# A change to a kernel

A Trainium2 kernel in raw Bass. Each change is traced through the code before it is run; then its result is given, and at the end why.

## The inputs

From the reference program:

~~~python
kernel_name = 'mk_metaformer_d2_conv_nchw256_r2_0f2673'
~~~

The reference program's inputs, by name, type and shape:

~~~text
x: float32 [2, 128, 48, 48]
L0_conv_qkv_w: float32 [384]
L0_conv_qkv_b: float32 [384]
L0_conv_out_w: float32 [128, 128]
L0_conv_pos_table: float32 [225, 8]
L0_ffn_router_w: float32 [8, 128]
L0_ffn_w1: float32 [8, 128, 128]
L0_ffn_b1: float32 [8, 128]
L0_ffn_w2: float32 [8, 128, 128]
L0_ffn_b2: float32 [8, 128]
L1_conv_W1: float32 [1, 1, 9, 1, 1]
L1_conv_W2: float32 [32, 1, 9, 9]
L1_conv_conv1_w: float32 [32, 128]
L1_conv_conv1_b: float32 [32]
L1_conv_conv2_w: float32 [128, 32]
L1_conv_conv2_b: float32 [128]
L1_conv_gn1_g: float32 [32]
L1_conv_gn1_b: float32 [32]
L1_conv_gnm_g: float32 [32]
L1_conv_gnm_b: float32 [32]
L1_conv_gn2_g: float32 [128]
L1_conv_gn2_b: float32 [128]
L1_ffn_gate_w: float32 [128, 16]
L1_ffn_gate_b: float32 [16]
L1_ffn_w1: float32 [16, 128, 256]
L1_ffn_w2: float32 [16, 128, 256]
L1_ffn_w3: float32 [16, 256, 128]
~~~

## The kernel

This version passes the check below. Parts that the changes do not touch are left out, as marked.

~~~python
import concourse.bass as bass
from concourse import mybir
from contextlib import ExitStack
def metaformer_program(nc, x_tok, params, consts, pos_bias, out_wT, conv1_wT, conv2_wT, w2_rows, w1_conv,
                       router_wT, gate_wT, gate_b, moe0_w1, moe0_w2, moe0_b1, moe0_b2, moe1_w12, moe1_w3, out):
    fp32 = mybir.dt.float32
    i32 = mybir.dt.int32
    ALU = mybir.AluOpType
    ACT = mybir.ActivationFunctionType
    AX = mybir.AxisListType.X
    ds = bass.ds
    P = 128
    NB = 2
    IMG = 48
    NT = IMG * IMG
    TT = NT // P
    HEADS, HD, WS, WK = 8, 16, 4, 8
# ... lines 18 to 22 left out
    GRID = NW + 1
    GROW = GRID * Q
    TG = 3
    NG = TT // TG
    EX = (8, 16)
    RING = 4
    GW = 1
    BITS = 4
    J = -(-((2 * NT + (P - 1) * EX[1]) // P) // RING) * RING
    WORDS = J // RING
# ... lines 33 to 39 stand in the diff
    HALF = NT // 4 // 2
    KX, KA = 9, 3
    names = {}
    ctx = ExitStack()
    with ctx:
        def sb(name, shape, dt=fp32):
            return ctx.enter_context(nc.sbuf_tensor(name, shape, dt))
        def S(name):
            if name not in names:
                names[name] = ctx.enter_context(nc.semaphore(name))
            return names[name]
        banks = [ctx.enter_context(nc.psum_tensor(f"bank{i}", [P, 512], fp32)) for i in range(8)]
        xs_dram = [nc.dram_tensor(f"sorted_x{b}", (J * P, P), fp32).ap() for b in range(NB)]
        ys_dram = [nc.dram_tensor(f"sorted_y{b}", (J * P, P), fp32).ap() for b in range(NB)]
        xv_dram = [nc.dram_tensor(f"windows{b}", (GRID * GROW, P), fp32).ap() for b in range(NB)]
        comb_dram = [nc.dram_tensor(f"combine{b}", (NG * ROWS, P), fp32).ap() for b in range(NB)]
        XT = [sb(f"residual{b}", [P, TT, P]) for b in range(NB)]
        TN = [sb(f"normed{b}", [P, TT, P]) for b in range(NB)]
        QY = [sb(f"qy{b}", [P, NT]) for b in range(NB)]
        big = sb("padded_or_w12", [P, EX[1] * 512 + 4 * RING * P])
        KG = [big[:, b * GRID * GROW:(b + 1) * GRID * GROW].rearrange("p (y n) -> p y n", n=GROW) for b in range(NB)]
        W = HW_ * KEYS
        o = NB * GRID * GROW
# ... lines 63 to 65 left out
        W12 = big[:, 0:EX[1] * 512].rearrange("p (e h) -> p e h", h=512)
        W3 = sb("w3", [P, EX[1], 2, P])
        n = EX[0] * P
        moe0 = sb("moe0_or_conv1", [P, 2 * n])
        W1E, W2E = (moe0[:, k * n:(k + 1) * n].rearrange("p (e c) -> p e c", c=P) for k in range(2))
        B1C = sb("moe0_b1", [P, EX[0]])
        B2D = sb("moe0_b2", [ROWS, DG])
        CM = [sb(f"chan_major{b}", [P, NT]) for b in range(NB)]
        o = 2 * HALF
        HC = [sb("conv_mid", [P, 2, HALF]), moe0[:, 0:o].rearrange("p (h n) -> p h n", n=HALF)]
# ... lines 76 to 82 stand in the diff
        PTB = gath[:, 8 * W:12 * W]
        PTS = [PTB[:, 2 * h * W:2 * (h + 1) * W].rearrange("p (n w m) -> p n w m", w=2, m=P) for h in range(2)]
        OS = [att2[:, (2 + h) * W:(3 + h) * W].rearrange("p (a h w q) -> p a h w q", a=2, h=2, q=Q) for h in range(2)]
        TOEP = sb("toeplitz", [P, KA * KX, P])
        CON = sb("consts", [P, 5 * P + HEADS // 2 + 2 + 32 + 7 * 32 + EMAX + J + TT + RING])
        IDN, TRI, ONE, G2, G8 = (CON[:, k * P:(k + 1) * P] for k in range(5))
# ... lines 89 to 106 left out
        RW = [sb("router_w", [P, EX[0]]), sb("gate_w", [P, EX[1]])]
        GB = sb("gate_b", [P, EX[1]])
        MXS = sb("score_max", [P, 2, HW_])
        RSM = sb("prob_sum", [P, 2, HW_])
        RRC = sb("prob_rsum", [P, 2, HW_])
        STT = [sb(f"ln_stats{b}", [P, TT, 6]) for b in range(NB)]
        LNV = sb("ln_values", [P, 6, TT])
        RT = sb("route", [P, 6, EMAX * TT])
        RS = sb("route_small", [P, 8, EMAX])
        RV = sb("route_rows", [P, 4, TT])
# ... lines 117 to 123 stand in the diff
        def carve(n, width):
            nonlocal o
            views = [att2[:, o + k * width:o + (k + 1) * width] for k in range(n)]
            o += n * width
            return views
        XTS, SG, HID = carve(2, P), carve(2, 256), carve(4, 256)
# ... lines 130 to 132 left out
        CMT = [a.rearrange("p (g n) -> p g n", n=P) for a in carve(NB, NG * P)]
        CMS = carve(1, 2 * P)[0]
        o = EX[1] * 512
        HB = [big[:, o + k * DG:o + (k + 1) * DG] for k in range(DRING)]
        XG, YG = ([big[:, o + (2 * k + h) * RING * P:o + (2 * k + h + 1) * RING * P].rearrange("p (r c) -> p r c", c=P)
                   for h in range(2)] for k in range(2))
        XS, YS = ([g[h][:, r, :] for h in range(2) for r in range(RING)] for g in (XG, YG))
        ZER = sb("zeros", [P, 512])
        GST = sb("gn_stats", [P, 6, 6])
        GVB = [sb(f"gn_values{b}", [P, 12]) for b in range(NB)]
        def of_step(a, wy, hf):
            return a[:, :].rearrange("p (r w h q) -> p r w h q", w=HW_, h=2, q=Q)[:, wy, :, hf, :]
        def attend(step, n):
            def at(k):
                b, s = divmod(n - k, STEPS)
                return (n - k, b, s // 2) if 0 <= b < NB else None
            step(n % 2, at)
        block = ctx.enter_context(nc.Block())
        def groups(kind, *where):
            return [(kind, *where, g) for g in range(NG)]
        def spread(first, last, pieces):
            marks = {}
            for n, *some in pieces:
                marks.setdefault(n, []).extend(some)
            assert all(first <= n < last for n in marks)
            for n in range(first, last):
                yield ("D", n)
                yield from marks.get(n, ())
        def every(start, step, pieces):
            return [(start + int(k * step), piece) for k, piece in enumerate(pieces)]
        def taps(b, first, last):
            return [("XT", b, m, min(m + 3, last)) for m in range(first, last, 3)]
# ... lines 165 to 170 stand in the diff
        order += spread(0, 4, [])
        order += [("RC", 0, 0), ("RE", 0, 0), ("RX", 0), *groups("YA", 1), ("LN", "LR", 0, 1)]
        order += spread(4, half + DLAG, [
            (7, ("SQ", "LR", 0, 1)), *every(10, 1, groups("RT", 0, 1)), *every(12, 4, groups("AN", "LR", 0, 1)),
            (17, ("RC", 0, 1)), (19, ("RE", 0, 1)), (33, ("RX", 1))])
        order += [("LN", "XL", 0)]
        order += spread(half + DLAG, DN + DLAG, [
            (55, ("SQ", "XL", 0)), *every(58, 1, groups("XG", 0)), *every(60, 3, groups("AN", "XL", 0)),
            (65, ("XC", 0)), (66, ("XCE", 0), ("GN", "XC", 0)), (69, ("GS", "XC", 0)), (71, ("GQ", "XC", 0)), (73, ("XCH", 0)),
            *every(75, 1, taps(0, 0, 54)), (93, ("GN", "XM", 0)), (95, ("GS", "XM", 0)), (97, ("GQ", "XM", 0)), (98, ("XMH", 0))])
        order += [("LN", "XL", 1), ("SQ", "XL", 1), *[("XU", 0, n) for n in range(8)], ("GN", "XU", 0), ("GS", "XU", 0), ("GQ", "XU", 0),
                  *groups("XUH", 0), *groups("XG", 1), ("XC", 1), ("XCE", 1), ("GN", "XC", 1), ("GS", "XC", 1), ("GQ", "XC", 1), ("XCH", 1),
                  *taps(1, 0, 9), *groups("XZ", 0), *groups("AN", "XL", 1), *taps(1, 9, 24),
                  *routing(1, 0), *taps(1, 24, 36), ("RC", 1, 0), ("RE", 1, 0), *taps(1, 36, 54), ("RS", 0),
                  ("GN", "XM", 1), ("GS", "XM", 1), ("GQ", "XM", 1), ("XMH", 1), *[("XU", 1, n) for n in range(8)],
                  ("GN", "XU", 1), ("GS", "XU", 1), ("GQ", "XU", 1), *groups("XUH", 1), *groups("XZ", 1),
                  *routing(1, 1), ("RC", 1, 1), ("RE", 1, 1), ("RS", 1),
                  *[("M", b) for b in range(NB)], *[("F", b) for b in range(NB)]]
        group_no = {ph: k for k, ph in enumerate(ph for ph in order if ph[0] in ("LNA", "YA", "RT", "XG", "XZ"))}
        lns = [ph[1:] for ph in order if ph[0] == "LN"]
        gns = [ph[1:] for ph in order if ph[0] == "GN"]
        normed_by = {"LNA": ("LNA",), "XG": ("XL",), "RT": ("LR",)}
# ... lines 193 to 196 left out
        def t_wait_all_read(eng, *ph):
            last = [group_no[(*ph, g)] for g in range(NG)]
# ... lines 199 to 202 left out
        def normed_group(pe, *ph):
            kind, *where, b, g = ph
            pe.wait_ge(S("ln_done"), lns.index((*normed_by[kind], *where, b)) * NG + g + 1)
            pe_group(pe, group_no[ph], [TN[b][:, g * TG + k, :] for k in range(TG)])
# ... lines 207 to 215 left out
        HBANK, YBANK, LBANK, XBANK = (2, 3), (4, 5), (7, 2), 6
        def gn_cols(ph):
            name, b = ph
            return banks[{"XC": C1, "XM": TAP, "XU": UP}[name][b][0]][:, DG:DG + 2]
# ... lines 220 to 224 left out
        def gather_part(t):
            return t // TG if t < TT - 1 else NG
        def run(**phases):
            for name, *where in order:
                if name in phases:
                    phases[name](*where)
        def tile_groups(eng, b, step, lag, experts=True):
            E = EX[1]
# ... lines 233 to 236 left out
            def group(q, h, w, first=False, last=False):
# ... lines 238 to 241 left out
                for r in range(RING if not last else lag):
                    def expert(k):
                        slot = r - k
                        bits = word["now"] if slot >= 0 else word["before"]
                        shift = BITS * (slot % RING)
# ... lines 247 to 261 left out
        def _(sp):
            for b in range(NB):
                sp.dma_start(XT[b][:, :, :], x_tok[b]).then_inc(S(f"x_in{b}"), 16)
# ... lines 265 to 273 left out
            sp.dma_start(W2E[:, :, :], moe0_w2).then_inc(S("moe0_in"), 16)
            sp.dma_start(B1C[:, :], moe0_b1).then_inc(S("moe0_in"), 16)
            sp.dma_start(B2D[:, :], moe0_b2).then_inc(S("moe0_in"), 16)
# ... lines 277 to 279 left out
            def windows_out(b):
                sp.wait_ge(S("ln_done"), (lns.index(("LNA", b)) + 1) * NG)
                two = grid(b)[0:NW].rearrange("(g two) x n c -> two g x n c", two=2)
                tn = TN[b][:, :, :].rearrange("p (g k) c -> p k g c", k=TG)
                for k, half, x0, p0, p1 in ((0, 0, 0, 0, P), (1, 0, 8, 0, P // 2), (1, 1, 0, P // 2, P), (2, 1, 4, 0, P)):
                    dst = two[half][:, x0:x0 + (p1 - p0) // Q].rearrange("g x n c -> (x n) g c")
                    sp.dma_start(dst, tn[p0:p1, k]).then_inc(S(f"window_rows{b}"), 16)
            def window_edges(b):
# ... lines 288 to 293 left out
                rows = xv_dram[b].rearrange("(y x a f) c -> y a x (f c)", y=GRID, x=GRID, a=WS)
                for a in range(WS):
                    sp.dma_start(rows[NW][a], rows[NW - 1][WS - 1]).then_inc(S(f"window_bottom{b}"), 16)
            def values(n):
                b, s = divmod(n, STEPS)
                row, hf = divmod(s, 2)
# ... lines 300 to 311 left out
                v = xs_dram[b].rearrange("(n r p) c -> n p r c", p=P, r=RING)
                for n in range(J // RING):
                    sp.dma_start(v[n], ZER[:, :].rearrange("p (r c) -> p r c", c=P)).then_inc(S(f"sorted_zero{b}"), 16)
            def combine_rows(b):
                sp.wait_ge(S("comb_out"), b + 1)
                sp.dma_start(comb_dram[b][0:P, :], CMS[:, 0:P]).then_inc(S(f"comb_stored{b}"), 16)
# ... lines 318 to 329 stand in the diff
                def load(q, h, b=b):
                    xs = xs_dram[b].rearrange("(q r p) c -> q p r c", p=P, r=RING)
                    if not isinstance(q, int) or q >= 2:
                        sp.wait_ge(S("x_transposed"), RING * (q - 1) + b * J)
                    elif b:
                        sp.wait_ge(S("x_transposed"), b * J)
                    sp.dma_start(XG[h], xs[ds(q, 1)].rearrange("o p r c -> p (o r) c")).then_inc(S(f"xs_in{h}"), 16)
# ... lines 337 to 356 left out
            for b in range(NB):
                windows_out(b)
            for b in range(NB):
                window_edges(b)
            for n in range(NB * STEPS):
                values(n)
            sp.wait_ge(S("attn_y"), NB * NW)
            sp.wait_ge(S("scores"), NB * STEPS)
# ... lines 365 to 375 stand in the diff
            moe(0)
            moe(1)
            for b in range(NB):
                for g in range(NG):
                    sp.wait_ge(S("out_ready"), b * NG + g + 1)
                    sp.dma_start(out[b, :, g * TG:(g + 1) * TG, :], XT[b][:, g * TG:(g + 1) * TG, :]).then_inc(S("out_stored"), 16)
            sp.wait_ge(S("out_stored"), 16 * NB * NG)
        @block.gpsimd
        def _(pool):
# ... lines 385 to 389 left out
            for a in range(KA):
                for r in range(4):
                    nc.gpsimd.tensor_tensor(TOEP[:, a * KX:(a + 1) * KX, 32 * r:32 * r + 32], I32.unsqueeze(1).broadcast_to([P, KX, 32]),
                                            W2R[:, 4 * a - r + 3, :].unsqueeze(2).broadcast_to([P, KX, 32]), ALU.mult)
            nc.gpsimd.tensor_scalar(BAND[:, :], DJ[:, 0:32], W1C[:, 1:2], None, ALU.mult).then_inc(S("band"), 1)
            for j in range(1, 7):
                nc.gpsimd.tensor_scalar(BND[:, :], DJ[:, 32 * j:32 * j + 32], W1C[:, j + 1:j + 2], None, ALU.mult).then_inc(S("band"), 1)
                pool.wait_ge(S("band"), 2 * j)
                nc.gpsimd.tensor_tensor(BAND[:, :], BAND[:, :], BND[:, :], ALU.add).then_inc(S("band"), 1)
                pool.wait_ge(S("band"), 2 * j + 1)
            for r in range(4):
                blk = TOEP[32 * r:32 * r + 32, KX + KX // 2, 32 * r:32 * r + 32]
                nc.gpsimd.tensor_tensor(blk, blk, BAND[32 * r:32 * r + 32, :], ALU.add).then_inc(S("toeplitz"), 1)
                pool.wait_ge(S("toeplitz"), r + 1)
            def queries(n, b, row):
                if n % STEPS == 0:
                    pool.wait_ge(S("q_ready"), NG * (b + 1))
# ... lines 407 to 409 left out
                nc.gpsimd.tensor_tensor(out_, of_step(QY[b], row, n % 2).unsqueeze(2).broadcast_to([P, HW_, HEADS // 2, Q]),
                                        HM.unsqueeze(1).unsqueeze(3).broadcast_to([P, HW_, HEADS // 2, Q]),
                                        ALU.mult).then_inc(S("qbd"), 1)
            def shift(n):
# ... lines 414 to 416 left out
                nc.gpsimd.tensor_tensor(sb_, sb_, MXS[:, hf, :].unsqueeze(2).broadcast_to([P, HW_, KEYS]), ALU.subtract).then_inc(S("shifted"), 1)
            def norm(n):
# ... lines 419 to 424 left out
                nc.gpsimd.tensor_tensor(pn, pe_, RRC[:, hf, :].unsqueeze(2).broadcast_to([P, HW_, KEYS]), ALU.mult).then_inc(S("probs"), 1)
            def att(hf, at):
# ... lines 427 to 432 left out
                    shift(at(0)[0])
                if at(-2):
                    queries(*at(-2))
            def add_normed(*ph):
                *ln, g = ph
# ... lines 438 to 453 stand in the diff
                pool.wait_ge(S(f"sorted_zero{b}"), 16 * (J // RING))
                for t in range(TT):
                    for k in range(2):
                        nc.gpsimd.indirect_dma_start(xs_dram[b], bass.IndirectOffsetOnAxis(ap=POS[b][:, k, t:t + 1], axis=0),
                                                     TN[b][:, t, :], None).then_inc(S(f"scattered{b}"), 16)
            def gather(b):
# ... lines 460 to 466 stand in the diff
                    for k in range(2):
# ... lines 468 to 474 stand in the diff
                hf = n % 2
                if n == 0:
                    for k in range(NB):
                        t_wait_all_read(pe, "LNA", k)
                pe.wait_ge(S("edge"), b + 1)
# ... lines 480 to 517 left out
            def att(hf, at):
# ... lines 519 to 528 left out
            def attended(b, g):
                if g == 0:
                    pe.wait_ge(S("attn_y"), NB * NW)
                pe_group(pe, group_no[("YA", b, g)], [QY[b][:, (g * TG + k) * P:(g * TG + k + 1) * P] for k in range(TG)])
            def route_a(l, b, g):
                E = EX[l]
# ... lines 535 to 539 left out
                def logits(g):
                    t_wait_read(pe, group_no[("RT", l, b, g)])
                    for t in range(g * TG, (g + 1) * TG):
                        ins = nc.tensor.matmul(banks[LBANK[l]][:, t * E:(t + 1) * E], CM[b][:, t * P:(t + 1) * P], RW[l][:, :], start=True, stop=True)
                    return ins
                normed_group(pe, "RT", l, b, g)
                if g:
                    logits(g - 1)
                if g == NG - 1:
                    logits(g).then_inc(S("logits"), 1)
            def comb_rows(b):
# ... lines 551 to 557 stand in the diff
                def hid(n):
                    b, m = divmod(n, NG * EX[0])
                    g, e = divmod(m, EX[0])
                    if n == 0:
                        pe.wait_ge(S("moe0_in"), 64)
                    if e == 0:
                        t_wait_read(pe, group_no[("RT", 0, b, g)])
                    if n >= 2:
                        pe.wait_ge(S("gelu"), n - 1)
                    nc.tensor.matmul(banks[HBANK[n % 2]][:, 0:DG], W1E[:, e, :], CM[b][:, g * DG:(g + 1) * DG],
                                     start=True, stop=True).then_inc(S("h_full"), 1)
# ... lines 569 to 586 stand in the diff
                    ym(n - DLAG)
            def route_b(b):
                E = EX[1]
                pe.wait_ge(S("chosen"), b + 1)
                nc.tensor.matmul(banks[6][:, 0:TT * E], TRI, RT[:, 5, 0:TT * E], start=True, stop=True)
                nc.tensor.matmul(banks[7][:, 0:TT * E], ONE, RT[:, 5, 0:TT * E], start=True, stop=True).then_inc(S("prefix"), 1)
            def moe(b):
                if b == 0:
                    pe.wait_ge(S("moe1_in"), 32)
                    for k in range(NB):
                        t_wait_all_read(pe, "RT", 1, k)
# ... lines 598 to 639 left out
            def conv1(b):
                t_wait_all_read(pe, "XG", b)
                if b == 0:
                    pe.wait_ge(S("comb_out"), NB)
                else:
                    pe.wait_ge(S("gelu"), DN)
# ... lines 646 to 648 left out
                        ins = nc.tensor.matmul(banks[C1[b][hh]][32 * r:32 * r + 32, 0:HALF], C1W[:, :],
                                               xin[:, hh * NW * NW // 2:(hh + 1) * NW * NW // 2, r, :], start=True, stop=True)
                ins.then_inc(S("conv1"), 1)
            def taps(b, first, last):
                if first == 0:
                    pe.wait_ge(S("hp_ready"), b + 1)
# ... lines 655 to 661 stand in the diff
                    ins = nc.tensor.matmul(banks[TAP[b][hh]][:, 0:HALF], TOEP[:, n, :],
                                           HP[b][:, hh * NW // 2 + a:hh * NW // 2 + a + NW // 2, kx:kx + IMG],
                                           start=(n == 0), stop=(n == KA * KX - 1))
                if last == 2 * KA * KX:
                    ins.then_inc(S("conv2"), 1)
            def conv2(b, n):
                k = len(UP[b])
                r, hh = divmod(n, 2)
# ... lines 670 to 677 left out
            def conv_sum(b, g):
                pe.wait_ge(S("z3_ready"), b * NG + g + 1)
                pe_group(pe, group_no[("XZ", b, g)], [QY[b][:, (g * TG + k) * P:(g * TG + k + 1) * P] for k in range(TG)])
            run(LNA=lambda *w: normed_group(pe, "LNA", *w), A=lambda n: attend(att, n), YA=attended, RT=route_a, RX=comb_rows, D=dense, RS=route_b, M=moe,
                XG=lambda *w: normed_group(pe, "XG", *w), XC=conv1, XT=taps, GS=group_stats, XU=conv2, XZ=conv_sum)
        @block.scalar
        def _(act):
# ... lines 685 to 687 left out
            def evac(dst, *ph):
                n, g = group_no[ph], ph[-1]
                t_wait_full(act, n)
                t_read(nc.scalar.activation(dst[:, g * TG * P:(g + 1) * TG * P], banks[n % 2][:, 0:TG * P], ACT.Copy), n)
            def lna(b, g):
# ... lines 693 to 696 left out
                src = banks[n % 2][:, 0:TG * P]
                nc.scalar.activation(QY[b][:, g * TG * P:(g + 1) * TG * P], src, ACT.Identity, bias=QS[:, 1:2], scale=QS[:, 0:1]).then_inc(S("q_ready"), 1)
# ... lines 699 to 727 left out
            def att(hf, at):
# ... lines 729 to 734 left out
                if hf == 0 and at(8):
                    y_out(*at(8)[1:])
            def logit_exp(l, b):
                act.wait_ge(S("logit_shift"), l * NB + b + 1)
                nc.scalar.activation(RT[:, 1, 0:TT * EX[l]], RT[:, 0, 0:TT * EX[l]], ACT.Exp).then_inc(S("logit_exp"), 1)
            def dense(n):
# ... lines 741 to 747 stand in the diff
                def xt(j, r):
                    act.wait_ge(S("x_transposed"), j + 1 + b * J)
                    if not isinstance(j, int) or b or j >= RING:
                        act.wait_ge(S("h_full1"), j + 1 - RING + b * J)
                    nc.scalar.activation(XTS[r][:, :], banks[r % 2][:, 0:P], ACT.Copy).then_inc(S("xt_out"), 1)
                def nonlin(j, r):
# ... lines 754 to 761 left out
                def step(j, r, h, expert, load):
                    ok = lambda k: not isinstance(j, int) or 0 <= j - k < J
                    if ok(0):
                        xt(j, r)
# ... lines 766 to 771 left out
                gv, n = GVB[b], gns.index((name, b))
                act.wait_ge(S("gn_var"), n + 1)
                nc.scalar.activation(gv[:, 6:7], gv[:, 5:6], ACT.Sqrt).then_inc(S("gn_std"), 1)
            def gn_coef(name, b):
                act.wait_ge(S("gn_coef"), gns.index((name, b)) + 1)
                return {"bias": GVB[b][:, 8:9], "scale": GVB[b][:, 7:8]}
# ... lines 778 to 784 stand in the diff
                norm = gn_coef("XC", b)
                act.wait_ge(S("pad_zero"), b + 1)
                for hh in range(2):
                    ins = nc.scalar.activation(HP[b][:, 1 + hh * NW // 2:1 + (hh + 1) * NW // 2, 4:4 + IMG],
                                               HC[b][:, hh, :].rearrange("p (a x) -> p a x", x=IMG), ACT.Identity, **norm)
                ins.then_inc(S("hp_ready"), 1)
            def conv_mid(b):
                norm = gn_coef("XM", b)
# ... lines 793 to 795 left out
            def conv2(b, n):
                cm = CM[b][:, :].rearrange("p (n y x) -> p n y x", y=WS, x=WS)
                r, hh = divmod(n, 2)
# ... lines 799 to 802 left out
            def conv_out(b, g):
                norm = gn_coef("XU", b)
                cols = slice(g * DG, (g + 1) * DG)
                nc.scalar.activation(QY[b][:, cols], CM[b][:, cols], ACT.Relu, **norm).then_inc(S("z3_ready"), 1)
            def route_a(l, b, g):
                if l == 1:
                    act.wait_ge(S("z3_ready"), (b + 1) * NG)
                evac(CM[b], "RT", l, b, g)
            act.wait_ge(S("consts_in"), 64)
            run(SQ=sqrt_of, LNA=lna, A=lambda n: attend(att, n), RT=route_a, RE=logit_exp, D=dense, M=moe,
                XG=lambda b, g: evac(QY[b], "XG", b, g), XCE=conv1, GQ=gn_sqrt, XCH=conv_padded, XMH=conv_mid, XU=conv2, XUH=conv_out)
        @block.vector
        def _(dve):
# ... lines 816 to 820 left out
            tt, ts = nc.vector.tensor_tensor, nc.vector.tensor_scalar
            def tile_stats(b, g):
                for t in range(g * TG, (g + 1) * TG):
                    ins = nc.vector.bn_stats(STT[b][:, t, :], XT[b][:, t, :])
                if g == NG - 1:
                    link(ins)
            def layer_norm(*ph):
                b, eps = ph[-1], 1e-5 if ph[0] == "LR" else 1e-6
# ... lines 829 to 831 left out
                tt(LNV[:, 0, :], me, mo, ALU.add)
                tt(LNV[:, 1, :], me, mo, ALU.subtract)
                link(tt(LNV[:, 2, :], ve, vo, ALU.add))
                ts(LNV[:, 0, :], LNV[:, 0, :], 0.5, None, ALU.mult)
                link(tt(LNV[:, 1, :], LNV[:, 1, :], LNV[:, 1, :], ALU.mult))
                link(nc.vector.scalar_tensor_tensor(LNV[:, 3, :], LNV[:, 1, :], float(P // 4), LNV[:, 2, :], ALU.mult, ALU.add))
                ts(LNV[:, 3, :], LNV[:, 3, :], 1.0 / P, eps, ALU.mult, ALU.add).then_inc(S("ln_var"), 1)
                dve.wait_ge(S("ln_std"), lns.index(ph) + 1)
                if ph == ("LR", 0, b):
                    dve.wait_ge(S(f"window_rows{b}"), 64)
                link(nc.vector.reciprocal(LNV[:, 5, :], LNV[:, 4, :]))
                for t in range(TT):
                    ins = ts(TN[b][:, t, :], XT[b][:, t, :], LNV[:, 0, t:t + 1], LNV[:, 5, t:t + 1], ALU.subtract, ALU.mult)
                    if t % TG == TG - 1:
                        ins.then_inc(S("ln_done"), 1)
            def first_stats(b):
                dve.wait_ge(S(f"x_in{b}"), 16)
                if b == 0:
                    dve.wait_ge(S("consts_in"), 64)
                    ts(QS[:, 0:1], QW, HD ** -0.5, None, ALU.mult)
                    ts(QS[:, 1:2], QB, HD ** -0.5, None, ALU.mult).then_inc(S("q_scaled"), 1)
                    for a in range(2):
                        ins = ts(OWP[:, a, :], OWT[:, :], PAR[:, a:a + 1], None, ALU.mult)
                    link(ins)
                for g in range(NG):
                    tile_stats(b, g)
            def edges():
                for k in range(NB):
                    t_wait_all_read(dve, "LNA", k)
                    right = KG[k].rearrange("p y (x a e) -> p x y a e", a=WS, e=WS)
                    link(nc.vector.tensor_copy(right[:, NW, 0:NW], right[:, NW - 1, 0:NW, :, WS - 1:WS].broadcast_to([P, NW, WS, WS])))
                    rows = KG[k].rearrange("p y (x a e) -> p y a x e", a=WS, e=WS)
                    nc.vector.tensor_copy(rows[:, NW], rows[:, NW - 1, WS - 1:WS].broadcast_to([P, WS, GRID, WS])).then_inc(S("edge"), 1)
            def three(ap):
                return ap.rearrange("p (w k) -> p w k", k=KEYS)
            def top(n):
# ... lines 868 to 871 left out
                tt(three(SB_[hf]), three(banks[2 + hf][:, 0:W]), BIAS[:, :].unsqueeze(1).broadcast_to([P, HW_, KEYS]), ALU.add).then_inc(S("biased"), 1)
                dve.wait_ge(S("biased"), n + 1)
                nc.vector.tensor_reduce(MXS[:, hf, :], three(SB_[hf]), AX, ALU.max).then_inc(S("maxed"), 1)
            def sums(n):
                hf = n % 2
                dve.wait_ge(S("exps"), n + 1)
                nc.vector.tensor_reduce(RSM[:, hf, :], three(PE_[hf]), AX, ALU.add).then_inc(S("summed"), 1)
# ... lines 879 to 882 left out
            def att(hf, at):
# ... lines 884 to 887 left out
            def add_group(m, b, g):
                t_wait_full(dve, m)
                xt = XT[b][:, g * TG:(g + 1) * TG, :]
                t_read(tt(xt, xt, banks[m % 2][:, 0:TG * P].rearrange("p (t c) -> p t c", c=P), ALU.add), m)
                t_wait_read(dve, m)
                tile_stats(b, g)
            def attended(b, g):
                add_group(group_no[("YA", b, g)], b, g)
            def route_views(l):
                E = EX[l]
                return (lambda k: RT[:, k, 0:TT * E].rearrange("p (t e) -> p t e", e=E), [RV[:, k, :] for k in range(4)],
                        lambda v: v.unsqueeze(2).broadcast_to([P, TT, E]), lambda v: v.unsqueeze(1).broadcast_to([P, TT, E]))
            def choose(l, b):
                E, n = EX[l], l * NB + b
# ... lines 902 to 905 left out
                if l:
                    link(tt(row(0), lg, over_t(GB[:, :]), ALU.add))
                    lg = row(0)
                link(nc.vector.tensor_reduce(v[0], lg, AX, ALU.max))
                tt(row(0), lg, over_e(v[0]), ALU.subtract).then_inc(S("logit_shift"), 1)
                dve.wait_ge(S("logit_exp"), n + 1)
                link(nc.vector.tensor_reduce(v[0], row(1), AX, ALU.add))
                link(nc.vector.reciprocal(v[1], v[0]))
                link(tt(row(1), row(1), over_e(v[1]), ALU.mult))
                for k in range(2):
                    link(nc.vector.tensor_reduce(v[k], row(1), AX, ALU.max))
                    link(tt(row(0), row(1), over_e(v[k]), ALU.is_equal))
                    link(tt(row(0), row(0), over_t(REV[:, 0:E]), ALU.mult))
                    link(nc.vector.tensor_reduce(v[2], row(0), AX, ALU.max))
                    link(tt(row(2 + k), row(0), over_e(v[2]), ALU.is_equal))
                    if k == 0:
                        link(nc.vector.scalar_tensor_tensor(row(1), row(2), -2.0, row(1), ALU.mult, ALU.add))
                if l:
                    tt(row(5), row(2), row(3), ALU.add).then_inc(S("chosen"), 1)
                link(tt(v[2], v[0], v[1], ALU.add))
                if l == 0:
                    link(nc.vector.tensor_scalar_max(v[2], v[2], 1e-12))
                link(nc.vector.reciprocal(v[3], v[2]))
                tt(GATE[b][:, 0, :], v[0], v[3], ALU.mult)
                ins = tt(GATE[b][:, 1, :], v[1], v[3], ALU.mult)
                if l == 0:
                    link(ins)
# ... lines 933 to 939 stand in the diff
                    dve.wait_ge(S("comb_stored0"), 32)
                n = NG * ROWS - P
# ... lines 942 to 962 stand in the diff
                row, v, over_e, over_t = route_views(l)
                dve.wait_ge(S("prefix"), b + 1)
                tot = RT[:, 0, 0:c].rearrange("p (e t) -> p e t", t=TT)
                one = RT[:, 1, 0:c].rearrange("p (e t) -> p e t", t=TT)
                nc.vector.memset(RT[:, 1, 0:c], 1.0).then_inc(S("dve_chain"), 1)
# ... lines 968 to 970 left out
                link(nc.vector.tensor_tensor_scan(RT[:, 4, 0:c], RT[:, 1, 0:c], RT[:, 0, 0:c], 0.0, ALU.mult, ALU.add))
                run_ = RT[:, 4, 0:c].rearrange("p (e t) -> p e t", t=TT)
                cnt, nt, st, en = (RS[:, k, 0:E] for k in range(4))
                nc.vector.tensor_copy(cnt, run_[:, :, TT - 1])
                link(tt(tot, run_, tot, ALU.subtract))
                tmp = RT[:, 1, 0:c].rearrange("p (e t) -> p e t", t=TT)
                link(tt(tmp, cnt.unsqueeze(2).broadcast_to([P, E, TT]), T128.unsqueeze(1).broadcast_to([P, E, TT]), ALU.is_gt))
                link(nc.vector.tensor_reduce(nt, tmp, AX, ALU.add))
                link(nc.vector.tensor_tensor_scan(en, ONE[:, 0:E], nt, 0.0, ALU.mult, ALU.add))
                link(tt(st, en, nt, ALU.subtract))
                link(nc.vector.scalar_tensor_tensor(RT[:, 4, 0:c].rearrange("p (t e) -> p e t", e=E), st.unsqueeze(2).broadcast_to([P, E, TT]),
                                                    float(P), tot, ALU.mult, ALU.add))
                link(tt(row(4), row(4), banks[6][:, 0:c].rearrange("p (t e) -> p t e", e=E), ALU.add))
                for k in range(2):
                    link(tt(row(0), row(2 + k), row(4), ALU.mult))
                    link(nc.vector.tensor_reduce(v[2], row(0), AX, ALU.add))
# ... lines 987 to 992 left out
                for hh in range(2):
                    link(tt(ej, en.unsqueeze(1).broadcast_to([P, jh, E]), JI[:, hh * jh:(hh + 1) * jh].unsqueeze(2).broadcast_to([P, jh, E]), ALU.is_le))
                    link(nc.vector.tensor_reduce(RT[:, 1, hh * jh:(hh + 1) * jh], ej, AX, ALU.add))
                link(nc.vector.tensor_scalar_min(RT[:, 1, 0:J], RT[:, 1, 0:J], float(E - 1)))
                er = RT[:, 1, 0:J].rearrange("p (g r) -> p g r", r=RING)
                link(tt(er, er, POW.unsqueeze(1).broadcast_to([P, WORDS, RING]), ALU.mult))
                link(nc.vector.tensor_reduce(RV4[:, 0:WORDS], er, AX, ALU.add))
                nc.vector.tensor_copy(EPK[b][:, :], RV4[:, 0:WORDS]).then_inc(S(f"experts{b}"), 1)
            def moe(b):
# ... lines 1002 to 1006 left out
                def first(j, r):
# ... lines 1008 to 1010 left out
                    tt(HID[r][:, :], SG[r % 2][:, :], banks[2 + r % 2][:, 256:512], ALU.mult).then_inc(S("hid1"), 1)
# ... lines 1012 to 1023 left out
            def combine(b):
                for g in range(NG):
                    for part in range(g, g + (2 if g == NG - 1 else 1)):
                        tiles = [t for t in range(g * TG, (g + 1) * TG) if gather_part(t) == part]
                        dve.wait_ge(S(f"gathered{part}"), 16 * 2 * len(tiles) * (b + 1))
                        for k in range(2):
                            for t in tiles:
                                ins = nc.vector.scalar_tensor_tensor(XT[b][:, t, :], G[k][:, t, :], GATE[b][:, k, t:t + 1], XT[b][:, t, :], ALU.mult, ALU.add)
# ... lines 1032 to 1034 left out
            def gn(ph, chunks, gamma, beta):
# ... lines 1036 to 1040 left out
                ts(gv[:, 0:1], gv[:, 2:3], 1.0, None, ALU.mult)
                link(tt(gv[:, 4:5], gv[:, 2:3], gv[:, 2:3], ALU.mult))
                tt(gv[:, 1:2], gv[:, 4:5], gv[:, 3:4], ALU.add).then_inc(S("gn_in"), 1)
# ... lines 1044 to 1046 left out
                link(tt(gv[:, 4:5], gv[:, 2:3], gv[:, 2:3], ALU.mult))
                link(tt(gv[:, 5:6], gv[:, 3:4], gv[:, 4:5], ALU.subtract))
                ts(gv[:, 5:6], gv[:, 5:6], 1e-5, None, ALU.add).then_inc(S("gn_var"), 1)
                dve.wait_ge(S("gn_std"), n + 1)
                link(nc.vector.reciprocal(gv[:, 9:10], gv[:, 6:7]))
                link(tt(gv[:, 7:8], gv[:, 9:10], gamma, ALU.mult))
                link(tt(gv[:, 10:11], gv[:, 2:3], gv[:, 7:8], ALU.mult))
                tt(gv[:, 8:9], beta, gv[:, 10:11], ALU.subtract).then_inc(S("gn_coef"), 1)
            def conv1(b):
                dve.wait_ge(S("hc_ready"), 2 * (b + 1))
                gn(("XC", b), [HC[b][:, hh, :] for hh in range(2)], N1G, N1B)
            def conv_mid(b):
                dve.wait_ge(S("conv2"), b + 1)
                dve.wait_ge(S("hp_ready"), b + 1)
                gn(("XM", b), [banks[TAP[b][hh]][:, 0:HALF] for hh in range(2)], NMG, NMB)
# ... lines 1062 to 1065 left out
            def conv_sum(b, g):
                if g == 0:
                    dve.wait_ge(S(f"normed_added{b}"), 2 * NG)
                add_group(group_no[("XZ", b, g)], b, g)
            def group_norm(name, b):
                {"XC": conv1, "XM": conv_mid, "XU": conv2}[name](b)
            run(LN=layer_norm, EDGE=edges, A=lambda n: attend(att, n), YA=attended, RC=choose, RX=comb_rows, D=dense, RS=slots, M=moe,
                GN=group_norm, XZ=conv_sum, F=combine)
def constants():
    import numpy as np
    P, E, J, TT = 128, 16, 52, 18
# ... lines 1077 to 1079 left out
    cols = [np.eye(P), p[:, None] < p[None, :], np.ones((P, P)),
# ... lines 1081 to 1083 left out
            np.broadcast_to(E - np.arange(E), (P, E)), np.broadcast_to(np.arange(J), (P, J)),
            np.broadcast_to(128 * np.arange(TT), (P, TT)), np.broadcast_to(16 ** np.arange(4), (P, 4))]
    return np.ascontiguousarray(np.concatenate([np.asarray(c, np.float32) for c in cols], axis=1))
def kernel(**inputs):
# ... lines 1088 to 1092 left out
    P = 128
# ... lines 1094 to 1111 left out
    bc = lambda v: np.broadcast_to(v, (P,) + v.shape)
# ... lines 1113 to 1132 left out
~~~

## The check

Each version is built for the chip and then run in the instruction-level simulator with its race detector on. The run must end, and the outputs must be finite and agree with the reference within bounds. A version can fail by a data race, a semaphore race, a deadlock, NaN or inf, wrong values, a read of memory that it has not written, or a refusal by the build. The simulator fills memory that was never written with NaN and refuses most reads of bytes that still belong to an earlier tile.

## Change 1, to the kernel above

~~~diff
--- before.py
+++ after.py
@@ -33,7 +33,7 @@
     EMAX = max(EX)
     DG = TG * P
     DN = NB * NG * EX[0]
-    DLAG, DRING = 4, 5
+    DLAG, DRING = 3, 4
     ROWS = EX[0] * TG
     C4 = 32
     CB, CX = NW + 2, IMG + 8
@@ -76,7 +76,6 @@
         HP = [sb("conv_padded", [P, CB, CX]), moe0[:, o:o + CB * CX].rearrange("p (a x) -> p a x", x=CX)]
         gath = sb("gathered_or_att", [P, 2 * TT * P])
         G = [gath[:, k * TT * P:(k + 1) * TT * P].rearrange("p (t c) -> p t c", c=P) for k in range(2)]
-        GB_ = [gath[:, k * 4 * DG:(k + 1) * 4 * DG].rearrange("p (e n) -> p e n", n=DG) for k in range(3)]
         SB_, PE_ = ([gath[:, (2 * k + h) * W:(2 * k + h + 1) * W] for h in range(2)] for k in range(2))
         PN_ = [gath[:, (4 + k) * W:(5 + k) * W] for k in range(4)]
         att2 = sb("att2_or_moe", [P, 14 * P])
@@ -117,7 +116,7 @@
         RV4 = sb("route_packed", [P, J // RING])
         EJ = sb("expert_cmp", [P, EMAX * J // 2])
         EPK = [sb(f"experts_of_tiles{b}", [P, WORDS], i32) for b in range(NB)]
-        COMB = sb("combine", [P, NG, EX[0], TG])
+        COMB = [sb(f"gates{b}", [P, NG, EX[0], TG]) for b in range(NB)]
         POS = [sb(f"slot{b}", [P, 2, TT], i32) for b in range(NB)]
         GATE = [sb(f"gate{b}", [P, 2, TT]) for b in range(NB)]
         o = 0
@@ -165,6 +164,9 @@
         def routing(l, b):
             return [("LN", "LR", l, b), ("SQ", "LR", l, b), *groups("RT", l, b)]
         half = DN // 2
+        SLOTS = NB * NG * (EX[0] + 1)
+        def y_slot(n):
+            return n + n // EX[0]
         order = [("LN", "LNA", 0), ("SQ", "LNA", 0), *groups("LNA", 0), ("LN", "LNA", 1), ("SQ", "LNA", 1), *groups("LNA", 1), ("EDGE",),
                  *[("A", n) for n in range(NB * STEPS + 8)],
                  *groups("YA", 0), *routing(0, 0), *groups("AN", "LR", 0, 0)]
@@ -318,12 +320,6 @@
                 sp.dma_start(comb_dram[b][P:NG * ROWS, :], CMS[0:NG * ROWS - P, P:2 * P]).then_inc(S(f"comb_stored{b}"), 16)
                 sp.wait_ge(S(f"comb_stored{b}"), 32)
                 sp.dma_start(CMT[b][0:ROWS, :, :], comb_dram[b].rearrange("(g r) p -> r g p", r=ROWS)).then_inc(S(f"comb_rows{b}"), 16)
-            def gates(k):
-                b, q = divmod(k, 2 * NG)
-                if k >= 3:
-                    sp.wait_ge(S("gated"), 4 * (k - 2))
-                rows = comb_dram[b][q * 4 * TG:(q + 1) * 4 * TG, :].rearrange("r p -> (r p)")
-                sp.dma_start(GB_[k % 3].rearrange("p e n -> p (e n)"), rows.unsqueeze(0).broadcast_to([P, 4 * DG])).then_inc(S(f"gates{k % 3}"), 16)
             def moe(b):
                 n = J // RING
                 ys = ys_dram[b].rearrange("(q r p) c -> q p r c", p=P, r=RING)
@@ -365,11 +361,7 @@
             sp.wait_ge(S("weighed"), NB * STEPS)
             sp.dma_start(W12, moe1_w12).then_inc(S("moe1_in"), 16)
             combine_rows(0)
-            for k in range(10):
-                gates(k)
             combine_rows(1)
-            for k in range(10, 4 * NG):
-                gates(k)
             sp.wait_ge(S("zeros_set"), 1)
             for b in range(NB):
                 zero_fill(b)
@@ -438,16 +430,9 @@
                 b, tiles = ln[-1], slice(g * TG, (g + 1) * TG)
                 pool.wait_ge(S("ln_done"), lns.index(tuple(ln)) * NG + g + 1)
                 nc.gpsimd.tensor_tensor(XT[b][:, tiles, :], XT[b][:, tiles, :], TN[b][:, tiles, :], ALU.add).then_inc(S(f"normed_added{b}"), 1)
-            def dense(n):
-                if n < DN:
-                    k = n // 4
-                    pool.wait_ge(S("gelu"), n + 1)
-                    if n % 4 == 0:
-                        pool.wait_ge(S(f"gates{k % 3}"), 16 * (k // 3 + 1))
-                    nc.gpsimd.tensor_tensor(HB[n % DRING], HB[n % DRING], GB_[k % 3][:, n % 4, :], ALU.mult).then_inc(S("gated"), 1)
             def pad(b):
                 if b == 1:
-                    pool.wait_ge(S("y_used"), DN)
+                    pool.wait_ge(S("y_used"), SLOTS)
                     nc.gpsimd.memset(HP[1][:, :, :], 0.0).then_inc(S("pad_zero"), 1)
             def scatter(b):
                 pool.wait_ge(S(f"routed{b}"), 1)
@@ -460,7 +445,7 @@
                 for h in range(2):
                     pool.wait_ge(S(f"ys_out{h}"), 16 * (b + 1) * through_buffer(h))
                 if b == 0:
-                    pool.wait_ge(S("gated"), DN)
+                    pool.wait_ge(S("y_read"), SLOTS)
                 for t in range(TT):
                     if b and t % TG == 0:
                         pool.wait_ge(S("out_ready"), t // TG + 1)
@@ -468,7 +453,7 @@
                         nc.gpsimd.indirect_dma_start(G[k][:, t, :], None, ys_dram[b],
                                                      bass.IndirectOffsetOnAxis(ap=POS[b][:, k, t:t + 1], axis=0)
                                                      ).then_inc(S(f"gathered{gather_part(t)}"), 16)
-            run(A=lambda n: attend(att, n), AN=add_normed, D=dense, XC=pad, RS=scatter, F=gather)
+            run(A=lambda n: attend(att, n), AN=add_normed, XC=pad, RS=scatter, F=gather)
         @block.tensor
         def _(pe):
             def scores(n, b, row):
@@ -551,7 +536,7 @@
                 pe.wait_ge(S("comb_set"), b + 1)
                 if b:
                     pe.wait_ge(S("comb_out"), b)
-                c = COMB[:, :, :, :].rearrange("p g e t -> p (g e t)")
+                c = COMB[b][:, :, :, :].rearrange("p g e t -> p (g e t)")
                 nc.tensor.transpose(banks[XBANK][:, 0:P], c[:, 0:P], IDN)
                 nc.tensor.transpose(banks[XBANK][0:NG * ROWS - P, P:2 * P], c[:, P:NG * ROWS], IDN).then_inc(S("comb_t"), 1)
             def dense(n):
@@ -569,18 +554,20 @@
                 def ym(n):
                     gg, e = divmod(n, EX[0])
                     b, g = divmod(gg, NG)
-                    acc = banks[YBANK[gg % 2]]
-                    pe.wait_ge(S("gated"), n + 1)
-                    if e == 0:
+                    slot = y_slot(n)
+                    acc = banks[YBANK[slot % 2]]
+                    pe.wait_ge(S("gelu"), n + 1)
+                    if slot >= 2:
+                        pe.wait_ge(S("y_read"), slot - 1)
+                    for t in range(TG):
+                        ins = nc.tensor.matmul(acc[:, t * P:(t + 1) * P], HB[n % DRING][:, t * P:(t + 1) * P], W2E[:, e, :], start=True, stop=True)
+                    ins.then_inc(S("y_used"), 1)
+                    if e == EX[0] - 1:
                         if g == 0:
                             pe.wait_ge(S(f"comb_rows{b}"), 16)
-                        if gg >= 2:
-                            pe.wait_ge(S("y_read"), gg - 1)
-                        nc.tensor.matmul(acc[:, 0:DG], CMT[b][0:ROWS, g, :], B2D[:, :], start=True, stop=False)
-                    for t in range(TG):
-                        ins = nc.tensor.matmul(acc[:, t * P:(t + 1) * P], HB[n % DRING][:, t * P:(t + 1) * P], W2E[:, e, :],
-                                               start=False, stop=(e == EX[0] - 1 and t == TG - 1))
-                    ins.then_inc(S("y_used"), 1)
+                        pe.wait_ge(S("y_read"), slot)
+                        nc.tensor.matmul(banks[YBANK[(slot + 1) % 2]][:, 0:DG], CMT[b][0:ROWS, g, :], B2D[:, :],
+                                         start=True, stop=True).then_inc(S("y_used"), 1)
                 if n < DN:
                     hid(n)
                 if n >= DLAG:
@@ -655,7 +642,7 @@
                     if b == 0:
                         pe.wait_ge(S("toeplitz"), 4)
                     else:
-                        pe.wait_ge(S("y_read"), NB * NG)
+                        pe.wait_ge(S("y_read"), SLOTS)
                 for m in range(first, last):
                     hh, n = divmod(m, KA * KX)
                     a, kx = divmod(n, KX)
@@ -741,7 +728,7 @@
                 if n < DN:
                     act.wait_ge(S("h_full"), n + 1)
                     if n >= DRING:
-                        act.wait_ge(S("y_used"), n - DRING + 1)
+                        act.wait_ge(S("y_used"), y_slot(n - DRING) + 1)
                     e = n % EX[0]
                     nc.scalar.activation(HB[n % DRING], banks[HBANK[n % 2]][:, 0:DG], ACT.Gelu, bias=B1C[:, e:e + 1]).then_inc(S("gelu"), 1)
             def moe(b):
@@ -778,7 +765,7 @@
             def conv1(b):
                 act.wait_ge(S("conv1"), b + 1)
                 if b == 1:
-                    act.wait_ge(S("y_used"), DN)
+                    act.wait_ge(S("y_used"), SLOTS)
                 for hh in range(2):
                     nc.scalar.activation(HC[b][:, hh, :], banks[C1[b][hh]][:, 0:HALF], ACT.Identity, bias=C1B).then_inc(S("hc_ready"), 1)
             def conv_padded(b):
@@ -933,7 +920,7 @@
                     tt(row(0), row(2), over_e(GATE[b][:, 0, :]), ALU.mult)
                     link(tt(row(1), row(3), over_e(GATE[b][:, 1, :]), ALU.mult))
                     parts = [RT[:, k, 0:c].rearrange("p (g t e) -> p g t e", e=E, t=TG) for k in range(2)]
-                    tt(COMB[:, :, :, :].rearrange("p g e t -> p g t e"), parts[0], parts[1], ALU.add).then_inc(S("comb_set"), 1)
+                    tt(COMB[b][:, :, :, :].rearrange("p g e t -> p g t e"), parts[0], parts[1], ALU.add).then_inc(S("comb_set"), 1)
             def comb_rows(b):
                 dve.wait_ge(S("comb_t"), b + 1)
                 if b:
@@ -942,21 +929,32 @@
                 nc.vector.tensor_copy(CMS[:, 0:P], banks[XBANK][:, 0:P])
                 nc.vector.tensor_copy(CMS[0:n, P:2 * P], banks[XBANK][0:n, P:2 * P]).then_inc(S("comb_out"), 1)
             def dense(n):
-                if n >= DLAG and (n - DLAG) % EX[0] == EX[0] - 1:
-                    added((n - DLAG) // EX[0])
-            def added(gg):
+                if n < DLAG:
+                    return
+                gg, e = divmod(n - DLAG, EX[0])
                 b, g = divmod(gg, NG)
-                if g == 0:
+                slot = y_slot(n - DLAG)
+                if g == 0 and e == 0:
                     dve.wait_ge(S(f"normed_added{b}"), NG)
-                dve.wait_ge(S("y_used"), EX[0] * (gg + 1))
+                    dve.wait_ge(S("comb_set"), b + 1)
+                if slot:
+                    dve.wait_ge(S("y_read"), slot)
+                dve.wait_ge(S("y_used"), slot + 1)
+                acc = banks[YBANK[slot % 2]]
+                for t in range(TG):
+                    xt = XT[b][:, g * TG + t, :]
+                    ins = nc.vector.scalar_tensor_tensor(xt, acc[:, t * P:(t + 1) * P], COMB[b][:, g, e, t:t + 1], xt, ALU.mult, ALU.add)
+                ins.then_inc(S("y_read"), 1)
+                if e == EX[0] - 1:
+                    added(gg, slot + 1)
+            def added(gg, slot):
+                b, g = divmod(gg, NG)
+                dve.wait_ge(S("y_read"), slot)
+                dve.wait_ge(S("y_used"), slot + 1)
                 xt = XT[b][:, g * TG:(g + 1) * TG, :]
-                tt(xt, xt, banks[YBANK[gg % 2]][:, 0:DG].rearrange("p (t c) -> p t c", c=P), ALU.add).then_inc(S("y_read"), 1)
-                if g:
-                    dve.wait_ge(S("y_read"), gg)
-                    tile_stats(b, g - 1)
-                if g == NG - 1:
-                    dve.wait_ge(S("y_read"), gg + 1)
-                    tile_stats(b, g)
+                tt(xt, xt, banks[YBANK[slot % 2]][:, 0:DG].rearrange("p (t c) -> p t c", c=P), ALU.add).then_inc(S("y_read"), 1)
+                dve.wait_ge(S("y_read"), slot + 1)
+                tile_stats(b, g)
             def slots(b):
                 l, E = 1, EX[1]
                 c = TT * E
~~~

### Trace

1. The hunks in order.
   - Constants: `DLAG, DRING` go from 4, 5 to 3, 4.
   - `GB_` views of `gath` go.
   - `COMB` becomes two tensors `gates0/1`, [P, 6, 8, 3].
   - `SLOTS` and `y_slot` are added.
   - sp: `gates(k)` and both loops go.
   - pool: `dense` goes; `pad` waits `y_used` >= SLOTS; gather waits `y_read` >= SLOTS.
   - PE: the transposes read `COMB[b]`; `ym` uses one slot per expert in banks 4/5, with a bias matmul in a slot of its own; taps wait on SLOTS.
   - ACT: the HB reuse wait uses `y_slot`; conv1 waits on SLOTS.
   - DVE: `choose` writes `COMB[b]`; `dense` applies the gate from PSUM into `XT`; `added` adds the bias slot and takes statistics.

2. Constants. NT = 2304, TT = 18, NG = 6, DN = 2·6·8 = 96, half = 48, SLOTS = 2·6·9 = 108. The spreads become 0..3, 4..50 and 51..98. The marks of the second run from 7 to 33, inside it. The third has 55 to 98, and `first <= n < last` holds for 98 < 99. The assertion passes.

3. Space. The HB views take 4·384 = 1536 columns behind column 8192 of `big`, which has 2048 there. `gates1` adds 6·8·3·4 = 576 bytes per partition. The total cannot be formed from the printed lines; growth is small.

4. Does any event still use pool's `D`? `run(A=..., AN=..., XC=pad, RS=scatter, F=gather)` skips it. With the block went the waits `gelu`, `gates{k}` and all `gated` increments. The users of `gated` were sp `gates`, PE `ym` and pool `gather`; `gates` goes and the waits of the other two are replaced. No stale wait is left in printed lines.

5. PE slots. `y_slot(n) = n + n // 8`: n=0→0, n=7→7, bias at 8, n=8→9, n=95→106, bias at 107. Total increments of `y_used`: 96 + 12 = 108 = SLOTS. Slot s waits `y_read` >= s-1, meaning slot s-2 in the same bank has been read. For the bias at slot+1, `pe.wait_ge(S("y_read"), slot)` is the same rule. The three matmuls of a slot each use `start=True` on disjoint columns and never accumulate. The Trainium skill's PSUM page says start clears bits of the bank and not data, so earlier columns survive.

6. HB reuse. ACT at n >= 4 waits `y_used` >= `y_slot(n-4)+1`. For n=4 that is 1: ym(0) is issued at D 3, ahead of hid(4) at D 4 on PE. For n=12, y_slot(8)+1 = 10, reached by ym(8) at D 11. hid(12) waits only for `gelu` >= 11. There is no cycle between PE and ACT.

7. Operands of the new DVE instruction: `acc` in PSUM, fp32; scalar `COMB[b][:, g, e, t:t+1]` is [P, 1] in SBUF; `xt` in SBUF. One PSUM tensor input only, which the skill's PSUM page allows. The output is the same `XT` address as an input, elementwise. Legal.

8. DVE chain. Slot s waits `y_read` >= s and `y_used` >= s+1, then increments `y_read` to s+1. Bias: `added(gg, slot+1)` waits 8 at gg=0, then `y_used` >= 9, increments to 9, waits 9 and takes statistics. Counts match 108 at the end.

9. Who writes `COMB[b]` before the read? `choose(0, b)` with `.then_inc(S("comb_set"), 1)`, on DVE under event `RC`. The reader waits `dve.wait_ge(S("comb_set"), b + 1)`, also on DVE. Question: does RC come before the first such wait? The order is `*routing(0, 0), *groups("AN", "LR", 0, 0)`, then `order += spread(0, 4, [])`, and only then `("RC", 0, 0), ("RE", 0, 0), ("RX", 0)`. The spread yields D 0, D 1, D 2, D 3.

10. DVE runs these. D 0, 1, 2: `if n < DLAG: return`. D 3: 3 < 3 is false, so gg = 0, e = 0, b = 0, g = 0, slot = 0. It emits `wait_ge(normed_added0, 6)`, which pool meets through the AN groups placed earlier. Next it emits `wait_ge(comb_set, 1)`. The only printed increment of `comb_set` is in `choose`, placed after D 3 in this same DVE stream. The value is 0 and DVE never gets to RC.

11. Can another engine raise it? PE's `comb_rows` only waits on `comb_set`. No other printed line increments it, and `choose` is where `COMB` is written. With the old DLAG = 4, D 3 did nothing on PE and DVE beyond hid(3); the lag of 3 brings the first consumer one event ahead of RC.

12. Consequences: PE's ym(0) writes slot 0 at D 3 and ym(1) slot 1; ym(2) waits `y_read` >= 1, which never comes. ACT stalls on `logit_exp`'s `logit_shift` wait. Everything stops.

13. Batch 1: RC(0,1) is marked at 17 and the first D with b=1 is 48+3 = 51, so that wait would be met. Only batch 0 is affected.

14. Does anything fail before the stall? ym(0) writes bank 4 once `gelu` >= 1. PE passed `attn_y` >= NB·NW in `attended` before that, so attention's output has been drained as far as printed lines show; the readers of banks 4 and 5 in attention are left out. The HB views lie inside the former range and ACT's first writes are unchanged. No earlier race appears.

15. Gather over `gath`: the removed `gated` wait guarded GB_, which no longer exists; `y_read` >= 108 follows all dense work. It closes, though unreached.

16. Weighing: the DVE self-wait at D 3 holds on every schedule and comes before any value reaches an output. The forecast is a deadlock, with the vector engine waiting on `comb_set` ahead of its own `choose(0, 0)`.

Verdict before the run: it deadlocks (chance of passing: 3 in 100).

### Result

The version deadlocked.

~~~text
DeadlockException: Deadlock detected!
simulate(): machine quiescent with 22 timeline(s) still parked — deadlock:
  core 0 I-3325: parked on SemWait { wait: SyncWait { sync_type: semaphore, id: 173, ant_name: Some("comb_set"), wait_mode: sem_ge_imm, wait_value: Some(1), wait_reg: None }, receive_overhead_ns: 29 }
  core 0 I-345: parked on SemWait { wait: SyncWait { sync_type: semaphore, id: 120, ant_name: Some("comb_out"), wait_mode: sem_ge_imm, wait_value: Some(1), wait_reg: None }, receive_overhead_ns: 0 }
  core 0 I-6474: parked on SemWait { wait: SyncWait { sync_type: semaphore, id: 175, ant_name: Some("logit_shift"), wait_mode: sem_ge_imm, wait_value: Some(1), wait_reg: None }, receive_overhead_ns: 8 }
  core 0 I-8028: parked on SemWait { wait: SyncWait { sync_type: semaphore, id: 173, ant_name: Some("comb_set"), wait_mode: sem_ge_imm, wait_value: Some(1), wait_reg: None }, receive_overhead_ns: 11 }
  core 0 I-915: parked on SemWait { wait: SyncWait { sync_type: semaphore, id: 106, ant_name: Some("ln_done"), wait_mode: sem_ge_imm, wait_value: Some(19), wait_reg: None }, receive_overhead_ns: 35 }
[cut]
~~~

## Trying a fix

Step 9 found it: I-3325 and I-8028 wait for comb_set 1, which RC raises after D 3. I-6474 (logit_shift) and I-345 (comb_out) follow. The cut at 4 must be DLAG. The same slip hides at SQ 7, SQ 55, GS 69 and GQ 71: per-expert y_read cannot advance while DVE waits there.

~~~diff
--- before.py
+++ after.py
@@ -171,13 +171,13 @@
                  *[("A", n) for n in range(NB * STEPS + 8)],
                  *groups("YA", 0), *routing(0, 0), *groups("AN", "LR", 0, 0)]
-        order += spread(0, 4, [])
+        order += spread(0, DLAG, [])
         order += [("RC", 0, 0), ("RE", 0, 0), ("RX", 0), *groups("YA", 1), ("LN", "LR", 0, 1)]
-        order += spread(4, half + DLAG, [
-            (7, ("SQ", "LR", 0, 1)), *every(10, 1, groups("RT", 0, 1)), *every(12, 4, groups("AN", "LR", 0, 1)),
+        order += spread(DLAG, half + DLAG, [
+            (4, ("SQ", "LR", 0, 1)), *every(10, 1, groups("RT", 0, 1)), *every(12, 4, groups("AN", "LR", 0, 1)),
             (17, ("RC", 0, 1)), (19, ("RE", 0, 1)), (33, ("RX", 1))])
         order += [("LN", "XL", 0)]
         order += spread(half + DLAG, DN + DLAG, [
-            (55, ("SQ", "XL", 0)), *every(58, 1, groups("XG", 0)), *every(60, 3, groups("AN", "XL", 0)),
-            (65, ("XC", 0)), (66, ("XCE", 0), ("GN", "XC", 0)), (69, ("GS", "XC", 0)), (71, ("GQ", "XC", 0)), (73, ("XCH", 0)),
+            (51, ("SQ", "XL", 0)), *every(58, 1, groups("XG", 0)), *every(60, 3, groups("AN", "XL", 0)),
+            (65, ("XC", 0)), (66, ("XCE", 0), ("GN", "XC", 0)), (67, ("GS", "XC", 0)), (68, ("GQ", "XC", 0)), (73, ("XCH", 0)),
             *every(75, 1, taps(0, 0, 54)), (93, ("GN", "XM", 0)), (95, ("GS", "XM", 0)), (97, ("GQ", "XM", 0)), (98, ("XMH", 0))])
         order += [("LN", "XL", 1), ("SQ", "XL", 1), *[("XU", 0, n) for n in range(8)], ("GN", "XU", 0), ("GS", "XU", 0), ("GQ", "XU", 0),
~~~

D 3 now follows RC. SQ at 4 needs only slot 0 written; SQ at 51 needs slot 52, below the limit set by y_read 54. After D 66 y_read is 72, enough for GS at 67 and GQ at 68. RC 17 with RE 19, and GN 93 with GS 95, also close: ym(92) needs 102, exactly reached. Left-out waits, the space total and a first full run of the gate arithmetic remain risks, so a pass is likely but not sure. Chance of passing: 80 in 100.

The patched version passed the check.

The run confirms that the patched order ends with right values; it was not run on a chip. It cures the fault and keeps the change. "must be DLAG" is too strong: RC before D 3 is what counts. No run tested the SQ, GS and GQ moves alone. That the old marks would deadlock is worked out from the slot counts, and it also rests on left-out lines: the body of `sqrt_of` and the wait of `gn` for the group sums of PE. GS at 95 has no slack: at 96, ym(93) would need `y_read` >= 103.

## Why change 1 failed

An engine's stream cannot pass a wait whose increment stands later in it, or in work that needs a later part of it. Here `order` puts D 3 ahead of ("RC", 0, 0), so with a lag of 3 the vector engine waits for the `comb_set` that its own `choose(0, 0)` raises later. Before the change the vector's `dense` did nothing until D 11, and PE needed `y_read` once per group. A chip would hang too; the Trainium skill's page on debugging hangs lists unsatisfiable semaphore waits as a cause.

The trace in hindsight. The forecast was right, and steps 9 and 10 decided it. Step 12 is false in "ym(1) slot 1" and in "ym(2) waits `y_read` >= 1, which never comes": after D 3 PE meets ("RX", 0) and parks in `comb_rows` on `comb_set`, while ym(1) belongs to D 4 and is never reached. The second `comb_set` line of the message fits this. The steps never tested the SQ and GS/GQ marks against the shorter slot chain; the patched version moves four of them. Step 14 rested on left-out readers; the pass of the patched version shows no race there in the simulator.

To carry over. When a pipeline lag shrinks or a consumer gains a wait on another phase's result, list each engine's stream around the first active trip and check that the producing phase comes earlier. Then check that phases waiting on another engine in mid-stream do not need slots freed only after them.
